# A change to a kernel

A Trainium2 kernel in raw Bass. Each change is traced through the code before it is run; then its result is given, and at the end why.

## The inputs

From the reference program:

~~~python
kernel_name = 'mk_xattn_ffn_d4_seqx_r8_f945d0'
~~~

The reference program's inputs, by name, type and shape:

~~~text
x: float32 [32, 128, 128]
ctx_768: float32 [32, 128, 96]
L0_xattn_Wv: float32 [64, 128]
L0_xattn_bv: float32 [64]
L0_xattn_Wt: float32 [64, 96]
L0_xattn_bt: float32 [64]
L0_ffn_router_w: float32 [8, 128]
L0_ffn_actor_w1: float32 [50, 128]
L0_ffn_actor_b1: float32 [50]
L0_ffn_actor_w2: float32 [6, 50]
L0_ffn_actor_b2: float32 [6]
L0_ffn_gate_w: float32 [8, 336, 128]
L0_ffn_up_w: float32 [8, 336, 128]
L0_ffn_down_w: float32 [8, 128, 336]
L1_xattn_Wq: float32 [128, 128]
L1_xattn_bq: float32 [128]
L1_xattn_Wk: float32 [96, 128]
L1_xattn_bk: float32 [128]
L1_xattn_Wv: float32 [96, 128]
L1_xattn_bv: float32 [128]
L1_ffn_Wr: float32 [128, 8]
L1_ffn_W1: float32 [8, 128, 512]
L1_ffn_W2: float32 [8, 512, 128]
L2_xattn_Wq: float32 [128, 128]
L2_xattn_bq: float32 [128]
L2_xattn_Wk: float32 [96, 128]
L2_xattn_bk: float32 [128]
L2_xattn_Wv: float32 [96, 128]
L2_xattn_bv: float32 [128]
L2_xattn_Wo: float32 [128, 128]
L2_xattn_bo: float32 [128]
L2_ffn_gate_W: float32 [8, 128]
L2_ffn_w1_e: float32 [8, 128, 512]
L2_ffn_w3_e: float32 [8, 128, 512]
L2_ffn_w2_e: float32 [8, 512, 128]
L2_ffn_w1_s: float32 [8, 128, 64]
L2_ffn_w3_s: float32 [8, 128, 64]
L2_ffn_w2_s: float32 [8, 64, 128]
L3_xattn_Wq: float32 [128, 128]
L3_xattn_bq: float32 [128]
L3_xattn_Wk: float32 [128, 96]
L3_xattn_bk: float32 [128]
L3_xattn_Wv: float32 [128, 96]
L3_xattn_bv: float32 [128]
L3_xattn_Wo: float32 [128, 128]
L3_xattn_bo: float32 [128]
L3_ffn_Wr: float32 [128, 8]
L3_ffn_br: float32 [8]
L3_ffn_W1: float32 [8, 128, 256]
L3_ffn_b1: float32 [8, 256]
L3_ffn_W2: float32 [8, 256, 128]
L3_ffn_b2: float32 [8, 128]
~~~

## The kernel

This version passes the check below. Parts that the changes do not touch are left out, as marked.

~~~python
from contextlib import ExitStack
import concourse.bass as bass
from concourse import mybir
ALU = mybir.AluOpType
ACT = mybir.ActivationFunctionType
AX = mybir.AxisListType
F32 = mybir.dt.float32
U32 = mybir.dt.uint32
P = 128
GROUPS = 8
T = 4
N = T * P
C = 96
EXPERTS = 8
# ... lines 15 to 18 left out
ACTOR, MAX_K = 50, 6
# ... lines 20 to 22 left out
ROWS = [112, 128, 128, 128]
PER_UNIT = [3, 4, 4, 2]
UNITS = [8, 8, 9, 8]
GATED = [True, False, True, False]
CHUNKS = [a * b for a, b in zip(PER_UNIT, UNITS)]
LAG = 2
HRING = 4
BANKS = 4
TRIP = CHUNKS[0]
OVER = 4
# ... lines 33 to 39 left out
RING = 8
HIDDEN = {1: 512, 2: 512, 3: 256}
CLEARED = ROWS_D // P // T // 7
DEPTH = 3
BEHIND = RING + DEPTH
# ... lines 45 to 52 left out
SEGMENTS = [ROUTED[0], ROUTED[1], SHARED[0], ROUTED[2], SHARED[1], ROUTED[3], ROUTED[4], ROUTED[5], ROUTED[6]]
TILES = [tile for segment in SEGMENTS for tile in segment]
# ... lines 55 to 59 left out
CHAIN = [(K, g) for K in (2, 3) for g in range(GROUPS)]
# ... lines 61 to 68 left out
    def __init__(self, sem, per, credit=0, units=LAYERS + 1, reps=GROUPS):
        self.sem, self.credit = sem, credit
        self.per = [per] * units if isinstance(per, int) else list(per) + [0] * (units - len(per))
        self.base = [reps * sum(self.per[:L]) for L in range(units)]
    def at(self, layer, g, k):
        return g * self.per[layer] + (self.base[layer] + self.credit + k)
def build(nc, d, out):
    with ExitStack() as ctx:
# ... lines 77 to 80 left out
        def semaphore(name):
            return ctx.enter_context(nc.semaphore(name))
        signals = []
        def signal(name, per, credit=0, **counted):
            s = Signal(semaphore(name), per, credit, **counted)
            signals.append(s)
            return s
        x = sb("x", [P, GROUPS, T, P])
        const = sb("const", [P, 2 * P + 4 + 64 + MAX_K + 8 + 16 + MAX_TILES])
        ident = const[:, 0:P]
        head_mask = const[:, P:P + 4]
        before = const[:, P + 4:P + 68].rearrange("p (e j) -> p e j", j=EXPERTS)
        iota1 = const[:, P + 68:P + 68 + MAX_K]
        tail = const[:, P + 68 + MAX_K:]
        earlier = tail[:, 0:P]
# ... lines 96 to 103 left out
        wd = sb("wd0", [P, CHUNKS[0], P])
# ... lines 105 to 128 left out
        xnT = sb("xnT", [P, N])
        xnT2 = sb("xnT2", [P, N])
        x2T = sb("x2T", [P, 4, N])
        qT = sb("qT", [P, 2, N])
        kbd = sb("kbd", [P, 2, T, N])
# ... lines 134 to 139 stand in the diff
        sums = sb("sums", [P, 2, HEADS])
        rsum = sb("rsum", [P, 2, HEADS])
        rwide = sb("rwide", [P, 2, P])
        ao_sum = sb("ao_sum", [P, P])
        ao = sb("ao", [P, T, P])
        aoT = sb("aoT", [P, N])
        tmp, tmp1 = ao, probT[:, 3, :, :]
        front = w_tile[:, :, :].rearrange("p r w -> p (r w)")
        xn0 = front[:, 0:N].rearrange("p (t d) -> p t d", t=T)
# ... lines 149 to 154 stand in the diff
            first = own[:, at:at + size]
            if len(wide) == 2:
                first = first.rearrange("p (t e) -> p t e", t=T)
# ... lines 158 to 170 left out
        gates = sb("gates", [P, 2, T, EXPERTS])
# ... lines 172 to 204 left out
        hid = sb("hid", [P, HRING, N])
        tg = sb("tg", [P, 2, N])
        uc = sb("uc", [P, 2, N])
        ytmp = sb("ytmp", [P, 2, T, P])
        wg_flat, wu_flat, wd_flat = (w[:, :, :].rearrange("p c r -> p (c r)") for w in (wg, wu, wd))
        xs, ys = (w[:, 0:RING * P].rearrange("p (r d) -> p r d", r=RING) for w in (wg_flat, wu_flat))
        w_ring = [w_tile[:, k, :] for k in range(WFRONT)]
# ... lines 212 to 217 stand in the diff
        wts = {L: nc.dram_tensor(f"wt{L}", (4 * P + EXPERTS * P, WIDTH[L]), F32).ap() for L in (1, 2, 3)}
        up = [bank(f"up{i}") for i in range(BANKS)]
        Y = bank("Y")
        A, B, D = bank("A"), bank("B"), bank("D")
        Y4 = Y[:, :].rearrange("p (t d) -> p t d", t=T)
        A4 = A[:, :].rearrange("p (t d) -> p t d", t=T)
        B4 = B[:, :].rearrange("p (t d) -> p t d", t=T)
        D4 = D[:, :].rearrange("p (t d) -> p t d", t=T)
        G, U, X = up[0:3]
        X4 = X[:, :].rearrange("p (t d) -> p t d", t=T)
        scores_in = [A4, up[3][:, :].rearrange("p (t d) -> p t d", t=T)]
        YT = Y[:, 0:P]
# ... lines 230 to 238 left out
        alone = semaphore("alone")
# ... lines 240 to 285 left out
        gates_done = two_signals("gates_done", 1)
        act1_psum = signal("act1_psum", [1, 0, 0, 0])
        act1 = signal("act1", [2, 0, 0, 0])
# ... lines 289 to 291 left out
        g_ready = signal("g_ready", [CHUNKS[0]])
        u_ready = signal("u_ready", [CHUNKS[0]])
# ... lines 294 to 302 stand in the diff
        pos_done = signal("pos_done", [0, 1, 1, 1])
        scattered = signal("scattered", [0, 16 * 2 * T, 16 * 2 * T, 16 * 2 * T])
        gathered = [signal(f"gathered{s}", [0, 0, 16 * T, 16 * T]) for s in range(2)]
        gathered_last = [[semaphore(f"gathered_last{b}_{s}") for s in range(2)] for b in range(YRING)]
# ... lines 307 to 319 left out
        def up_bank(L, i, which=0):
            return 2 * (i % 2) + which, i // 2
        def in_trip(trip):
            turns = turns_of(0) if trip == GROUPS else []
            for s in range(TRIP + (OVER if trip == GROUPS else 0)):
                chunk = TRIP * trip + s if 0 <= trip < GROUPS else None
                group0 = trip + 1 if trip + 1 < GROUPS else None
                group1, s1 = (trip - 1, s) if s >= OVER else (trip - 2, s + TRIP)
                now = [turn for i, turn in enumerate(turns) if OVER - 1 + i * TRIP // len(turns) == s]
# ... lines 329 to 338 stand in the diff
            return [(inside(n - DEPTH), inside(n), inside(n - 1)) for n in range(a, b + DEPTH)]
        def slot_turns(S):
            out = []
            for k, (s0, s1) in SPAN.items():
                turns = turns_of(k)
                out += [turn for i, turn in enumerate(turns) if s0 + i * (s1 - s0) // len(turns) == S]
            half = (len(out) + 1) // 2
            return out[:half], out[half:]
        def around(S):
            n, r = divmod(S, PAIRS)
            group = lambda m: CHAIN[m] if 0 <= m < len(CHAIN) else None
            return group(n), group(n - 1), group(n + 1), r
        def stored_by_act(n):
            return n < FIRST[1] or n >= FIRST[7]
# ... lines 353 to 377 left out
        LN1, LN2 = 0, 1
        block = ctx.enter_context(nc.Block())
        @block.sync
        def _(sp):
# ... lines 382 to 398 left out
            sp.dma_start(wd[0:ROWS[0], :, :], d["wd0"]).then_inc(rest_loaded, 16)
            sp.dma_start(x[:, 1:GROUPS, :, :], d["x"][1:GROUPS].rearrange("g t p d -> p g t d")).then_inc(rest_loaded, 16)
# ... lines 401 to 409 left out
            def clear(k, a, b):
                rows = lists[k].rearrange("(p r a) d -> p r (a d)", p=P, a=T)
                for j in range(a, b):
                    sp.dma_start(rows[:, j * CLEARED:(j + 1) * CLEARED, :],
                                 zeros.unsqueeze(1).to_broadcast([P, CLEARED, N])).then_inc(zeroed[k], 16)
            def trip(g):
# ... lines 416 to 420 left out
                if 1 <= g < GROUPS:
# ... lines 422 to 426 left out
                if g == GROUPS - 1:
                    for k, name in enumerate(PARTS[2]):
# ... lines 429 to 435 stand in the diff
                        transfers(turns)
            def relay(g):
                for L in {1: [1], 3: [2], 5: [3]}.get(g, []):
                    n = HIDDEN[L] // P
                    by_row = wts[L].rearrange("(e p) w -> p e w", p=P)
                    for e0, e1 in ((0, EXPERTS), (EXPERTS, EXPERTS + 3)):
# ... lines 442 to 446 left out
                        if L == 3:
# ... lines 448 to 451 left out
                            sp.dma_start(by_row[:, e0:e1, B2_AT:B2_AT + P],
                                         d["b2_3"].rearrange("(e r) -> e r", r=P)[0:some, :].unsqueeze(0)
                                         .to_broadcast([P, some, P])).then_inc(relaid, 16)
# ... lines 455 to 458 left out
            def tile_row(n):
                _, u, j = TILES[n]
                return sp.value_load(table[0:1, u % 2, 1, j:j + 1], min_val=0, max_val=ROWS_D - P)
            row_of = {}
# ... lines 463 to 471 left out
            def load_weights(n):
# ... lines 473 to 477 left out
                if r >= WRING:
                    m = max(k for k in range(n) if ROUTED_NO[k] == r - WRING)
                    sp.wait_ge(tile_y_read if TILES[m][0] == 3 else tile_y, m + 1)
                sp.dma_start(w_ring[r % WRING][:, 0:WIDTH[L]], wts[L][bass.ds(e * P, P), :])\
                    .then_inc(wt_loaded[r % WRING], 16)
            def store_tile(n):
                r = ROUTED_NO[n]
                row = row_of.pop(n)
                sp.wait_ge(tile_y_read, n + 1)
                sp.dma_start(list_of(TILES[n][1])[bass.ds(row, P), :], ys[:, r % RING, :])\
                    .then_inc(y_stored[r % RING], 16)
            def transfers(turns):
                for down, rows, up_ in turns:
                    if rows is not None and TILES[rows][1] is not None:
# ... lines 492 to 500 stand in the diff
                            for n in range(FIRST[8], FIRST[8] + 4):
                                load_tile(n)
                                load_weights(n)
                        for n in range(up_ + 1 - BEHIND, up_ + 1):
                            if not stored_by_act(n):
                                store_tile(n)
            def slot(S):
                n, r = divmod(S, PAIRS)
                if S == SLOTS[0]:
                    sp.wait_ge(proj[1].sem, proj[1].at(1, GROUPS - 1, 3))
# ... lines 511 to 523 left out
            sp.wait_ge(out_done, 16 * GROUPS)
        W0_DMAS = 16 * (1 + 15 + 3)
        @block.tensor
        def _(pe):
# ... lines 528 to 531 left out
            def transpose_norm(K, g, w):
                pe.wait_ge(xn_done[K > 0][w].sem, xn_done[K > 0][w].at(K, g, 1))
                rows, to = ((xn2 if w == LN2 else xn) if K else xn0), (A, D, X, X)[K]
                for t in range(T):
                    mm = pe.transpose(to[:, t * P:(t + 1) * P], rows[:, t, :], ident)
                mm.then_inc(xnT_psum[K > 0][w].sem, 1)
# ... lines 538 to 542 left out
            def queries1(g):
                pe.wait_ge(xnT_done[1][LN1].sem, xnT_done[1][LN1].at(1, g, 1))
                pe.matmul(D[:, :], wq[:, 0, :], xnT[:, :], start=True, stop=True).then_inc(proj[1].sem, 1)
            def keys1(g):
                pe.wait_ge(ctx1_loaded, 16 * (g + 1))
                pe.wait_ge(proj_read[1].sem, proj_read[1].at(1, g, 1))
                pe.matmul(D[:, :], wk[:, 0, :], ctxT2[:, 1, :], start=True, stop=True).then_inc(proj[1].sem, 1)
            def values1(g):
                pe.wait_ge(proj_read[1].sem, proj_read[1].at(1, g, 2))
                for t in range(T):
                    mm = pe.matmul(D4[:, t, :], ctxT2[:, 1, t * P:(t + 1) * P], wv[:, 0, :], start=True, stop=True)
                mm.then_inc(proj[1].sem, 1)
            def cosine_products(K, g):
                pe.wait_ge(proj_read[K > 0].sem, proj_read[K > 0].at(K, g, 4))
                pe.sem_inc(alone, 1)
                for j, sq in ((0, vsq), (T, tsq)):
                    for t in range(T):
                        mm = pe.matmul(B[:, j + t:j + t + 1], sq[:, t * P:(t + 1) * P], ones[0:HID0, 0:1],
                                       start=True, stop=True)
                mm.then_inc(cos_psum.sem, 1)
                for t in range(T):
                    mm = pe.matmul(A4[:, t, :], vT[:, t * P:(t + 1) * P], tT[:, t * P:(t + 1) * P],
# ... lines 565 to 570 left out
            def scores1(g):
                pe.wait_ge(proj_read[1].sem, proj_read[1].at(1, g, 3))
                for t in range(T):
                    c = slice(t * P, (t + 1) * P)
                    mm = pe.matmul(D4[:, t, :], qT[:, 1, c], kT[:, c], start=True, stop=True)
                mm.then_inc(score.sem, 1)
            def transpose_probs1(g):
                pe.wait_ge(exp_done.sem, exp_done.at(1, g, 1))
                for t in range(T):
                    mm = pe.transpose(D4[:, t, :], prob[:, 2, t, :], ident)
                mm.then_inc(probT_psum.sem, 1)
# ... lines 582 to 593 left out
            def project_v(K, g):
                pe.wait_ge(kbd_done.sem, kbd_done.at(K, g, 1))
                for t in range(T):
                    mm = pe.matmul(X4[:, t, :], ctxT2[:, g % 2, t * P:(t + 1) * P], wv[:, K - 1, :], start=True, stop=True)
# ... lines 598 to 610 left out
            def transpose_probs(K, g, r, i):
# ... lines 612 to 614 left out
                for h in range(T):
                    mm = pe.transpose(B4[:, h, :], prob[:, q % 4, h, :], ident)
                mm.then_inc(probT_psum.sem, 1)
            def weigh_values(K, g, t):
# ... lines 619 to 622 left out
                for j in range(4):
                    cols = slice(32 * j, 32 * j + 32)
                    mm = pe.matmul(D[cols, :], va[:, g % 2, t, cols], probT[:, j, :, :].rearrange("p i q -> p (i q)"),
# ... lines 626 to 631 left out
            def project_out(K, g):
                pe.wait_ge(aoT_done.sem, aoT_done.at(K, g, T))
                for t in range(T):
                    mm = pe.matmul(X4[:, t, :], aoT[:, t * P:(t + 1) * P], wo[:, K - 2, :], start=True, stop=True)
                mm.then_inc(wo_done.sem, 1)
            def route(K, g):
# ... lines 638 to 641 left out
                for t in range(T):
                    mm = pe.matmul(to[:, t * EXPERTS:(t + 1) * EXPERTS], rows[:, t * P:(t + 1) * P], wr[:, K, :],
                                   start=True, stop=True)
                mm.then_inc(logits[K > 0].sem, 1)
            def places(K, g):
                pe.wait_ge(mask_done.sem, mask_done.at(K, g, 1))
                pe.sem_inc(alone, 1)
# ... lines 649 to 651 left out
                for t in range(T):
                    mm = pe.matmul(to[:, (t + 1) * EXPERTS:(T + 1) * EXPERTS].rearrange("p (u e) -> p u e", e=EXPERTS),
                                   ones[:, :], mask[:, t, :].unsqueeze(1).to_broadcast([P, T - t, EXPERTS]),
                                   start=False, stop=True, skip_group_check=True)
                mm.then_inc(place_psum.sem, 1)
            def actor_hidden(g):
                pe.wait_ge(x2T_done.sem, x2T_done.at(0, g, 1))
                pe.matmul(A[0:ACTOR, :], aw1[:, :], xnT0, start=True, stop=True).then_inc(act1_psum.sem, 1)
            def actor_logits(g):
                pe.wait_ge(act_dve.sem, act_dve.at(0, g, 2))
                pe.sem_inc(alone, 1)
                for t in range(T):
                    mm = pe.matmul(B[:, 64 + t * MAX_K:64 + (t + 1) * MAX_K], aa[:, t * P:(t + 1) * P],
                                   aw2[:, :], start=True, stop=True)
                mm.then_inc(act2_psum.sem, 1)
            def layer0(g, s):
                if s == 3:
                    transpose_norm(0, g, LN1)
                if s == 4:
                    project0(0, g)
                if s == 6:
# ... lines 673 to 699 stand in the diff
                if s == 19:
                    route(1, g)
                if s == 22:
                    places(1, g)
            def up_product(g, i):
                if i == 0:
                    pe.wait_ge(x2T_done.sem, x2T_done.at(0, g, 1))
                for which, w, ready in ((0, wg, g_ready), (1, wu, u_ready)):
                    b, turn = up_bank(0, i, which)
                    pe.wait_ge(up_read[b].sem, up_read[b].at(0, g, turn))
# ... lines 710 to 731 stand in the diff
                    if group1 is not None:
                        layer1(group1, s1)
            def transpose_rows(n):
                r = ROUTED_NO[n]
                if n == 0 or TILES[n - 1][1] != TILES[n][1]:
# ... lines 737 to 743 stand in the diff
                pe.transpose(XT, xs[:, r % RING, :], ident).then_inc(xsT_psum, 1)
            def tile_up(n):
                L, u, j = TILES[n]
                w = weights_of(n)
                if u is None:
# ... lines 749 to 764 left out
                for c in range(HIDDEN[L] // P):
                    mm = pe.matmul(bank_g[:, c * P:(c + 1) * P], w[:, c * P:(c + 1) * P], rows, start=True, stop=True)
                mm.then_inc(tile_g, 1)
                if L == 2:
                    pe.wait_ge(tile_h, n)
                    for c in range(HIDDEN[L] // P):
                        mm = pe.matmul(U[:, c * P:(c + 1) * P], w[:, HIDDEN[L] + c * P:HIDDEN[L] + (c + 1) * P], rows,
                                       start=True, stop=True)
                    mm.then_inc(tile_u, 1)
            def tile_down(n, turned):
# ... lines 775 to 781 left out
                for c in range(HIDDEN[L] // P):
                    mm = pe.matmul(YT, hT[:, n % 2, c * P:(c + 1) * P],
# ... lines 784 to 795 left out
            def slot(S):
                now, behind, ahead, r = around(S)
                last, _, _, rl = around(S - 1)
# ... lines 799 to 871 left out
        def _(act):
# ... lines 873 to 878 left out
            def evacuate_norm(K, g, w):
                act.wait_ge(xnT_psum[K > 0][w].sem, xnT_psum[K > 0][w].at(K, g, 1))
                rows, out_ = (A, D, X, X)[K], (xnT2 if w == LN2 else xnT)[:, :] if K else xnT0
                act.activation(out_, rows[:, :], ACT.Copy).then_inc(xnT_done[K > 0][w].sem, 1)
                if w == LN2 and K in (0, 2):
                    act.activation(x2T[:, g % 2 if K == 0 else g % 4, :], rows[:, :], ACT.Copy).then_inc(x2T_done.sem, 1)
# ... lines 885 to 892 left out
            def read_queries1(g):
                act.wait_ge(proj[1].sem, proj[1].at(1, g, 1))
                act.activation(qT[:, 1, :], D[:, :], ACT.Identity, bias=bqs[:, 0:1], scale=float(P) ** -0.5)\
                    .then_inc(proj_read[1].sem, 1)
            def read_keys1(g):
                act.wait_ge(proj[1].sem, proj[1].at(1, g, 2))
                act.activation(kT, D[:, :], ACT.Copy).then_inc(proj_read[1].sem, 1)
# ... lines 900 to 917 left out
            def read_values(K, g):
                act.wait_ge(proj[K > 0].sem, proj[K > 0].at(K, g, 3))
                act.activation(va[:, g % 2, :, :], X4[:, :, :], ACT.Copy).then_inc(proj_read[K > 0].sem, 1)
# ... lines 921 to 928 left out
            def evacuate_probs(K, g, r, i):
                act.wait_ge(probT_psum.sem, probT_psum.at(K, g, 2 * r + i + 1))
                act.activation(probT[:, (2 * r + i) % 4, :, :], B4[:, :, :], ACT.Copy).then_inc(probT_done.sem, 1)
# ... lines 932 to 934 left out
            def layer0(g, s):
                if s == 3:
                    evacuate_norm(0, g, LN1)
                if s == 4:
# ... lines 939 to 964 stand in the diff
                if s == 21:
                    exp_logits(1, g)
            def hidden(g, i):
                rows = ROWS[0]
                b, turn = up_bank(0, i)
                act.wait_ge(g_ready.sem, g_ready.at(0, g, i + 1))
# ... lines 971 to 983 stand in the diff
                        layer1(group1, s1)
                    tile_turns(turns)
            def tile_hidden(n):
                L = TILES[n][0]
# ... lines 988 to 997 left out
            def store_tile(n):
                _, u, j = TILES[n]
# ... lines 1000 to 1012 left out
            def slot(S):
                now, behind, ahead, r = around(S)
                last, _, _, rl = around(S - 1)
# ... lines 1016 to 1043 left out
            run(trip, slot, end, act)
        @block.vector
        def _(dve):
            dve.memset(ctxT2[C:C + 1, :, :], 1.0).then_inc(started, 1)
            dve.wait_ge(started, 2)
            dve.wait_ge(w_loaded, W0_DMAS)
# ... lines 1050 to 1058 stand in the diff
                    dve.wait_ge(resid[K > 0].sem, resid[K > 0].at(K, g, 1))
                dve.wait_ge(mom_done[K > 0][w].sem, mom_done[K > 0][w].at(K, g, 0))
                dve.sem_inc(alone, 1)
                for t in range(T):
                    ins = dve.bn_stats(stats[:, 2 * (K > 0) + w, t, :], x[:, g, t, :])
                ins.then_inc(stats_done[K > 0][w].sem, 1)
                dve.wait_ge(stats_done[K > 0][w].sem, stats_done[K > 0][w].at(K, g, 1))
                dve.sem_inc(alone, 1)
                for t in range(T):
                    ins = dve.bn_aggr(moments[:, 2 * (K > 0) + w, t, :], stats[:, 2 * (K > 0) + w, t, :])
                ins.then_inc(mom_done[K > 0][w].sem, 1)
# ... lines 1070 to 1078 left out
            def clamp_norms(g):
                dve.wait_ge(cos_psum.sem, cos_psum.at(0, g, 1))
                dve.tensor_scalar(norm2[:, :], B[:, 0:2 * T], NORM2_MIN, None, ALU.max).then_inc(norm_read.sem, 1)
            def cosines(g):
                dve.wait_ge(cos_psum.sem, cos_psum.at(0, g, 3))
                for t in range(T):
                    ins = dve.tensor_scalar(rden[:, t, :], B4[:, t, :], norm[:, t:t + 1], 1.0 / COS_EPS,
                                            ALU.mult, ALU.min)
                ins.then_inc(cos_dve.sem, 1)
                dve.wait_ge(cos_dve.sem, cos_dve.at(0, g, 1))
                dve.tensor_tensor(tmp[:, :, :], A4[:, :, :], rden, ALU.mult).then_inc(cos_dve.sem, 1)
            def add_cosines(g):
                dve.wait_ge(cos_dve.sem, cos_dve.at(0, g, 2))
                dve.tensor_tensor(x[:, g, :, :], x[:, g, :, :], tmp[:, :, :], ALU.add).then_inc(resid[0].sem, 1)
# ... lines 1093 to 1095 left out
            def evacuate_probs1(g):
                dve.wait_ge(probT_psum.sem, probT_psum.at(1, g, 1))
                dve.tensor_copy(probT[:, 2, :, :], D4[:, :, :]).then_inc(probT_done.sem, 1)
# ... lines 1099 to 1123 left out
            def divide_rows1(g):
                dve.wait_ge(av_done.sem, av_done.at(1, g, 1))
                dve.reciprocal(rsum[:, 0, 0:T], sums[:, 0, 0:T]).then_inc(rsum_done.sem, 1)
                dve.wait_ge(rsum_done.sem, rsum_done.at(1, g, 1))
                dve.tensor_tensor(tmp1, D4[:, :, :], rsum[:, 0, 0:T].unsqueeze(2).to_broadcast([P, T, P]),
                                  ALU.mult).then_inc(ao_done.sem, 1)
# ... lines 1130 to 1203 left out
            def find_rows(K, g):
                dve.wait_ge(place_psum.sem, place_psum.at(K, g, 1))
                wide, rows = [P, T, EXPERTS], D if K < 2 else X
                dve.tensor_tensor(place[:, :, :], rows[:, 0:T * EXPERTS].rearrange("p (t e) -> p t e", t=T),
                                  next_row[:, :].unsqueeze(1).to_broadcast(wide), ALU.add).then_inc(rstep.sem, 1)
                dve.wait_ge(rstep.sem, rstep.at(K, g, 1))
                dve.tensor_tensor(next_row[:, :], next_row[:, :], rows[:, T * EXPERTS:(T + 1) * EXPERTS], ALU.add)\
                    .then_inc(rstep.sem, 1)
                dve.wait_ge(gates_done[K > 0].sem, gates_done[K > 0].at(K, g, 1))
# ... lines 1213 to 1217 left out
                ins.then_inc(rstep.sem, 1)
                dve.wait_ge(rstep.sem, rstep.at(K, g, 3))
                dve.tensor_reduce(picked[:, :, :].rearrange("p s t -> p (s t)"),
                                  pick[:, :, :, :].rearrange("p s t e -> p (s t) e"), AX.X, ALU.add)\
                    .then_inc(rstep.sem, 1)
                dve.wait_ge(rstep.sem, rstep.at(K, g, 4))
                dve.tensor_copy(routes[:, g, :, :], picked[:, :, :])
                dve.tensor_copy(pos[:, g, :, :], picked[:, 0:2, :]).then_inc(pos_done.sem, 1)
            def combine(K, g, s):
# ... lines 1227 to 1232 left out
                for t in range(T):
                    ins = dve.scalar_tensor_tensor(out=x[:, g, t, :], in0=yg[g % YRING if K == 4 else 0][:, s, t, :],
                                                   scalar=routes[:, g, 2 + s, t:t + 1], in1=x[:, g, t, :],
                                                   op0=ALU.mult, op1=ALU.add)
                ins.then_inc((combined if s else cstep).sem, 1)
            def layer0(g, s):
                if s == 0:
                    norm_moments(0, g, LN1)
                if s == 2:
# ... lines 1242 to 1284 stand in the diff
                if s == 21:
                    rank_sum(1, g)
                if s == 22:
                    gate_finish(1, g)
                if s == 23:
                    find_rows(1, g)
            def hidden(g, i):
                rows, (b, turn) = ROWS[0], up_bank(0, i)
                dve.wait_ge(t_ready.sem, t_ready.at(0, g, i + 1))
# ... lines 1294 to 1319 stand in the diff
                def after(k):
                    dve.wait_ge(tstep.sem, tstep.at(u, 0, k))
# ... lines 1322 to 1326 left out
                dve.tensor_tensor(tcmp, filled[:, :].unsqueeze(2).to_broadcast(per_list),
                                  tile_start.unsqueeze(1).to_broadcast(per_list), ALU.is_gt).then_inc(tstep.sem, 1)
                after(2)
                dve.tensor_reduce(ntile[:, :], tcmp, AX.X, ALU.add).then_inc(tstep.sem, 1)
                after(3)
                dve.tensor_tensor(ncmp, ntile[:, :].unsqueeze(1).to_broadcast([P, EXPERTS, EXPERTS]),
                                  before, ALU.mult).then_inc(tstep.sem, 1)
                after(4)
                dve.tensor_reduce(tprev[:, :], ncmp, AX.X, ALU.add).then_inc(tstep.sem, 1)
                after(5)
                dve.tensor_tensor(tend[:, :], tprev[:, :], ntile[:, :], ALU.add).then_inc(tstep.sem, 1)
                after(6)
                dve.tensor_tensor(jcmp, iota_tile.unsqueeze(2).to_broadcast(per_tile),
                                  tend[:, :].unsqueeze(1).to_broadcast(per_tile), ALU.is_ge).then_inc(tstep.sem, 1)
                after(7)
                dve.tensor_tensor(jcmp2, jcmp, ntile[:, :].unsqueeze(1).to_broadcast(per_tile),
                                  ALU.mult).then_inc(tstep.sem, 1)
                after(8)
                dve.tensor_reduce(tile_e[:, :], jcmp, AX.X, ALU.add)
                dve.tensor_reduce(tile_o[:, :], jcmp2, AX.X, ALU.add).then_inc(tstep.sem, 1)
# ... lines 1347 to 1349 left out
                dve.scalar_tensor_tensor(out=tile_r[:, :], in0=tile_e[:, :], scalar=float(LIST // P),
                                         in1=tile_k[:, :], op0=ALU.mult, op1=ALU.add).then_inc(tstep.sem, 1)
# ... lines 1352 to 1391 left out
            def slot(S):
                now, behind, ahead, r = around(S)
                last, _, _, rl = around(S - 1)
                before_last, _, _, rb = around(S - 2)
# ... lines 1396 to 1439 left out
        def _(pool):
# ... lines 1441 to 1462 left out
            def count_before(K, g):
                full = [P, T, EXPERTS, EXPERTS]
                pool.wait_ge(compared[K > 0].sem, compared[K > 0].at(K, g, 1))
                pool.tensor_tensor(eq[K > 0][:, :, :, :], eq[K > 0][:, :, :, :], before.unsqueeze(1).to_broadcast(full),
                                   ALU.mult).then_inc(rank_pool[K > 0].sem, 1)
# ... lines 1468 to 1470 left out
            def scatter(K, g, some=range(2 * T)):
# ... lines 1472 to 1475 left out
                pool.sem_inc(alone, 1)
# ... lines 1477 to 1482 left out
            def gather(K, g, s):
# ... lines 1484 to 1487 left out
                pool.sem_inc(alone, 1)
# ... lines 1489 to 1493 left out
            def layer0(g, s):
                if s == 0:
# ... lines 1496 to 1514 stand in the diff
                if s >= TRIP:
                    scatter(1, g, range(2 * (s - TRIP), 2 * (s - TRIP) + 2))
            def add_bias(K, g):
                pool.wait_ge(xn_done[K > 0][LN1].sem, xn_done[K > 0][LN1].at(K, g, 1))
                pool.sem_inc(alone, 1)
                pool.tensor_tensor(x[:, g, :, :], x[:, g, :, :],
                                   bo[:, K - 2, :].unsqueeze(1).to_broadcast([P, T, P]), ALU.add)\
                    .then_inc(bo_done.sem, 1)
            def hidden(g, i):
                rows = ROWS[0]
                for which in (0, 1):
                    b, turn = up_bank(0, i, which)
# ... lines 1527 to 1547 stand in the diff
                now, behind, ahead, r = around(S)
                coming = around(S + PAIRS)[2]
# ... lines 1550 to 1552 left out
                if r == 2 and ahead:
                    inverse_deviation(*ahead, LN1)
                if r == 2 and behind:
                    inverse_deviation(*behind, LN2)
# ... lines 1557 to 1567 left out
def kernel(**inputs):
# ... lines 1569 to 1572 left out
    ident = np.eye(P, dtype=np.float32)
    head_mask = (np.arange(P)[:, None] // HD % 4 == np.arange(4)[None, :]).astype(np.float32)
    before = np.broadcast_to(np.tril(np.ones((EXPERTS, EXPERTS), np.float32), -1).reshape(1, 64), (P, 64))
# ... lines 1576 to 1622 left out
~~~

## The check

Each version is built for the chip and then run in the instruction-level simulator with its race detector on. The run must end, and the outputs must be finite and agree with the reference within bounds. A version can fail by a data race, a semaphore race, a deadlock, NaN or inf, wrong values, a read of memory that it has not written, or a refusal by the build. The simulator fills memory that was never written with NaN and refuses most reads of bytes that still belong to an earlier tile. The race detector takes semaphore waits and drains, with what follows from them, as order. Queue order serves between TensorE's matmuls and transposes, except in the row-tile case below; on another engine it does not order a compute instruction's write after an earlier compute instruction's read, whatever the distance. It also counts as data races, when nothing orders them, two engines on one PSUM bank and 32-partition quadrant, reads included; two matmuls from different row tiles of one tiling mode into one bank and quadrant; and two Pool instructions in which different Q7 cores both read or both write the same 16 partitions, the cores being counted from each operand's start partition. A wait on an engine's compute instruction covers its earlier compute instructions. Most reads of SBUF or PSUM bytes last written under another tensor's name are refused, padding included.

## Change 1, to the kernel above

~~~diff
--- before.py
+++ after.py
@@ -134,6 +134,8 @@
         kT = kbd[:, 1, 0, :]
         va = sb("va", [P, 2, T, P])
         val = kbd[:, 1, 1, :].rearrange("p (t d) -> p t d", t=T)
+        one_row = va[0:EXPERTS, :, :, :].rearrange("p k t d -> p (k t d)")[:, 0:EXPERTS * ROWS[0]]\
+            .rearrange("p (e r) -> p e r", e=EXPERTS)
         nmax = sb("nmax", [P, 2, T])
         prob = sb("prob", [P, 4, T, P])
         probT = sb("probT", [P, 4, T, P])
@@ -149,6 +151,8 @@
         xnT0 = front[:, N:2 * N]
         zeros = front[:, 2 * N:3 * N]
         own = front[:, 3 * N:5 * N]
+        wide_gates = front[0:ROWS[0], 5 * N:13 * N].rearrange("p (e n) -> p e n", e=EXPERTS)
+        gT = front[0:EXPERTS, 13 * N:14 * N]
         def gating(name, at, shape):
             wide = shape[1:]
             size = wide[0] * (wide[1] if len(wide) > 1 else 1) * (wide[2] if len(wide) > 2 else 1)
@@ -212,6 +216,7 @@
         w_ring += [w[:, RING * P:RING * P + WIDTH[2]] for w in (wg_flat, wu_flat)]
         w_ring += [wd_flat[:, k * WIDTH[2]:(k + 1) * WIDTH[2]] for k in range(2)]
         xsT = sb("xsT", [P, 2, P])
+        yT = ytmp[:, 0, :, :].rearrange("p t d -> p (t d)")
         yg = [ytmp, x2T[:, 0:2, :].rearrange("p s (t d) -> p s t d", t=T), x2T[:, 2:4, :].rearrange("p s (t d) -> p s t d", t=T)]
         hT = hid[:, 0:2, :]
         lists = [nc.dram_tensor(f"list{k}", (ROWS_D, P), F32).ap() for k in range(3)]
@@ -294,9 +299,11 @@
         t_ready = signal("t_ready", [CHUNKS[0]])
         up_read = [signal(f"up_read{b}", [CHUNKS[0] // 2], 1) for b in range(BANKS)]
         hid_ready = signal("hid_ready", [CHUNKS[0]], 2)
-        y_ready = signal("y_ready", [EXPERTS])
-        y_read = signal("y_read", [EXPERTS], 1)
-        x_added = signal("x_added", [EXPERTS], 1)
+        y_ready = signal("y_ready", [2])
+        y_read = signal("y_read", [1], 1)
+        x_added = signal("x_added", [1])
+        wide_psum = signal("wide_psum", [1 + EXPERTS])
+        wide_done = signal("wide_done", [1 + EXPERTS])
         mask_done = signal("mask_done", [0, 1, 1, 1])
         place_psum = signal("place_psum", [0, 1, 1, 1])
         rstep = signal("rstep", [0, 4, 4, 4])
@@ -329,10 +336,9 @@
                 yield s, chunk, group0, group1 if 0 <= group1 < GROUPS else None, s1, now
         def due(trip, s):
             n = TRIP * trip + s - LAG
-            last = TRIP * GROUPS
-            down = n if 0 <= n < last else None
-            e = n // PER_UNIT[0] - 1
-            return down, e if n % PER_UNIT[0] == 0 and 0 <= e < last // PER_UNIT[0] and n <= last else None
+            return n if 0 <= n < TRIP * GROUPS else None
+        def late(trip, s):
+            return (trip, TRIP + s) if 0 <= trip < GROUPS and s < LAG else (None, None)
         def turns_of(k):
             a, b = FIRST[k], FIRST[k + 1]
             inside = lambda n: n if a <= n < b else None
@@ -429,7 +435,7 @@
                         sp.dma_start(w_shared[:, k * HIDDEN[2]:(k + 1) * HIDDEN[2]].rearrange("p (c r) -> p c r", r=P),
                                      d[name][:, CHUNKS[2] - 4:CHUNKS[2], :]).then_inc(shared_loaded, 16)
                 if g == GROUPS:
-                    sp.wait_ge(y_ready.sem, y_ready.at(0, GROUPS - 1, EXPERTS))
+                    sp.wait_ge(y_ready.sem, y_ready.at(0, GROUPS - 1, 1))
                     for done in zeroed:
                         sp.wait_ge(done, 16 * 7)
                     for *_, turns in in_trip(g):
@@ -492,9 +498,7 @@
                         if rows not in row_of:
                             load_tile(rows)
                             load_weights(rows)
-                        if stored_by_act(rows):
-                            row_of[rows - BEHIND] = None
-                        elif TILES[rows][2] >= BEHIND:
+                        if TILES[rows][2] >= BEHIND and not stored_by_act(rows):
                             store_tile(rows - BEHIND)
                     if rows is None and up_ is not None and TILES[up_][1] is not None:
                         if up_ + 1 == FIRST[8]:
@@ -673,27 +677,32 @@
                     cosine_products(0, g)
                 if s == 8:
                     spread_norms(0, g)
-                if s == 14:
+                if s == 12:
                     transpose_norm(0, g, LN2)
-                if s == 15:
+                if s == 13:
                     route(0, g)
                     actor_hidden(g)
-                if s == 20:
+                if s == 18:
                     actor_logits(g)
+                if s == 21:
+                    turn_gates(g)
+                if s >= 22:
+                    for e in (2 * (s - 22), 2 * (s - 22) + 1):
+                        spread_gates(g, e)
             def layer1(g, s):
+                if s == 6:
+                    transpose_norm(1, g, LN1)
                 if s == 7:
-                    transpose_norm(1, g, LN1)
+                    queries1(g)
                 if s == 8:
-                    queries1(g)
+                    keys1(g)
                 if s == 9:
-                    keys1(g)
+                    values1(g)
                 if s == 10:
-                    values1(g)
-                if s == 11:
                     scores1(g)
+                if s == 12:
+                    transpose_probs1(g)
                 if s == 13:
-                    transpose_probs1(g)
-                if s == 14:
                     weigh_values1(g)
                 if s == 18:
                     transpose_norm(1, g, LN2)
@@ -710,22 +719,44 @@
                     pe.matmul(up[b][0:ROWS[0], :], w[:, i, :], x2T[:, g % 2, :], start=True, stop=True)\
                         .then_inc(ready.sem, 1)
             def down_product(g, i):
-                rows, e, c = ROWS[0], i // PER_UNIT[0], i % PER_UNIT[0]
+                rows = ROWS[0]
                 pe.wait_ge(hid_ready.sem, hid_ready.at(0, g, i + 1))
-                if c == 0:
-                    pe.wait_ge(y_read.sem, y_read.at(0, g, e))
-                for t in range(T):
-                    mm = pe.matmul(Y4[:, t, :], hid[0:rows, i % HRING, t * P:(t + 1) * P], wd[0:rows, i, :],
-                                   start=(c == 0 and t == 0), stop=(c == PER_UNIT[0] - 1), skip_group_check=True)
-                if c == PER_UNIT[0] - 1:
+                if i == 0:
+                    pe.wait_ge(y_read.sem, y_read.at(0, g, 0))
+                mm = pe.matmul(Y[:, :], wd[0:rows, i, :], hid[0:rows, i % HRING, :],
+                               start=(i == 0), stop=(i == CHUNKS[0] - 1))
+                if i == CHUNKS[0] - 1:
                     mm.then_inc(y_ready.sem, 1)
+            def turn_sum(g):
+                pe.wait_ge(y_read.sem, y_read.at(0, g, 1))
+                for t in range(T):
+                    mm = pe.transpose(D4[:, t, :], yT[:, t * P:(t + 1) * P], ident)
+                mm.then_inc(y_ready.sem, 1)
+            def turn_gates(g):
+                pe.wait_ge(gates_done[0].sem, gates_done[0].at(0, g, 1))
+                pe.wait_ge(act1.sem, act1.at(0, g, 1))
+                for t in range(T):
+                    mm = pe.transpose(A[0:EXPERTS, t * P:(t + 1) * P], gates[:, g % 2, t, :], ident)
+                mm.then_inc(wide_psum.sem, 1)
+            def spread_gates(g, e):
+                if e < 2:
+                    pe.wait_ge(wide_done.sem, wide_done.at(0, g, 1))
+                else:
+                    pe.wait_ge(wide_done.sem, wide_done.at(0, g, e))
+                pe.matmul((A, B)[e % 2][0:ROWS[0], :], one_row[:, e, :], gT, start=True, stop=True)\
+                    .then_inc(wide_psum.sem, 1)
             def trip(g):
                 for s, chunk, group0, group1, s1, turns in in_trip(g):
                     if chunk is not None:
                         up_product(g, s)
-                    down, _ = due(g, s)
+                    down = due(g, s)
                     if down is not None:
                         down_product(*divmod(down, TRIP))
+                    group, sl = late(g, s)
+                    if group is not None:
+                        layer0(group, sl)
+                    if g > 0 and s == LAG:
+                        turn_sum(g - 1)
                     tile_turns(turns)
                     if group0 is not None:
                         layer0(group0, s)
@@ -737,7 +768,7 @@
                     if n:
                         pe.wait_ge(tile_y_read, n)
                     else:
-                        pe.wait_ge(y_read.sem, y_read.at(0, GROUPS - 1, EXPERTS))
+                        pe.wait_ge(y_read.sem, y_read.at(0, GROUPS - 1, 1))
                 else:
                     pe.wait_ge(xsT_done, r)
                 pe.wait_ge(xs_loaded[r % RING], 16 * (r // RING + 1))
@@ -939,26 +970,37 @@
                     read_rows0(g)
                 if s == 5:
                     read_context0(g)
-                if s == 14:
+                if s == 12:
                     evacuate_norm(0, g, LN2)
-                if s == 15:
+                if s == 13:
                     act.wait_ge(act1_psum.sem, act1_psum.at(0, g, 1))
                     act.activation(ay, A[0:ACTOR, :], ACT.Identity, bias=ab1[:, 0:1]).then_inc(act1.sem, 1)
-                if s == 17:
+                if s == 15:
                     exp_logits(0, g)
-                if s == 18:
+                if s == 16:
                     act.wait_ge(act_pool.sem, act_pool.at(0, g, 2))
                     act.activation(ath, ay2, ACT.Tanh, scale=GELU_A).then_inc(act1.sem, 1)
+                if s == 21:
+                    act.wait_ge(wide_psum.sem, wide_psum.at(0, g, 1))
+                    act.activation(gT, A[0:EXPERTS, :], ACT.Copy).then_inc(wide_done.sem, 1)
+                if s >= 22:
+                    for e in (2 * (s - 22), 2 * (s - 22) + 1):
+                        act.wait_ge(wide_psum.sem, wide_psum.at(0, g, e + 2))
+                        act.activation(wide_gates[:, e, :], (A, B)[e % 2][0:ROWS[0], :], ACT.Copy)\
+                            .then_inc(wide_done.sem, 1)
+            def evacuate_sum(g):
+                act.wait_ge(y_ready.sem, y_ready.at(0, g, 1))
+                act.activation(yT, Y[:, :], ACT.Copy).then_inc(y_read.sem, 1)
             def layer1(g, s):
+                if s == 6:
+                    evacuate_norm(1, g, LN1)
                 if s == 7:
-                    evacuate_norm(1, g, LN1)
+                    read_queries1(g)
                 if s == 8:
-                    read_queries1(g)
+                    read_keys1(g)
                 if s == 9:
-                    read_keys1(g)
-                if s == 10:
                     read_values1(g)
-                if s == 12:
+                if s == 11:
                     exponentials1(g)
                 if s == 18:
                     evacuate_norm(1, g, LN2)
@@ -971,13 +1013,15 @@
                 act.wait_ge(hid_ready.sem, hid_ready.at(0, g, i - 1))
                 act.activation(tg[0:rows, i % 2, :], up[b][0:rows, :], ACT.Tanh, scale=0.5)\
                     .then_inc(t_ready.sem, 1)
-                b, turn = up_bank(0, i, 1)
-                act.wait_ge(u_ready.sem, u_ready.at(0, g, i + 1))
-                act.activation(uc[0:rows, i % 2, :], up[b][0:rows, :], ACT.Copy).then_inc(up_read[b].sem, 1)
             def trip(g):
                 for s, chunk, group0, group1, s1, turns in in_trip(g):
                     if chunk is not None:
                         hidden(g, s)
+                    group, sl = late(g, s)
+                    if group is not None:
+                        layer0(group, sl)
+                    if g > 0 and s == LAG - 1:
+                        evacuate_sum(g - 1)
                     if group0 is not None:
                         layer0(group0, s)
                     if group1 is not None:
@@ -1050,9 +1094,10 @@
             dve.wait_ge(x_loaded, 16)
             dve.wait_ge(consts, 4)
             dve.tensor_copy(next_row[:, :], list_start)
+            dve.tensor_copy(one_row, ident[0:EXPERTS, 0:EXPERTS].unsqueeze(2).to_broadcast([EXPERTS, EXPERTS, ROWS[0]]))
             def norm_moments(K, g, w):
                 if w == LN1 and K == 1:
-                    dve.wait_ge(x_added.sem, x_added.at(0, g, EXPERTS))
+                    dve.wait_ge(x_added.sem, x_added.at(0, g, 1))
                 if w == LN1 and K > 1:
                     dve.wait_ge(combined.sem, combined.at(K, g, 1))
                 if w == LN2:
@@ -1242,43 +1287,42 @@
                     normalize(0, g, LN1)
                 if s == 6:
                     clamp_norms(g)
+                if s == 8:
+                    cosines(g)
                 if s == 9:
-                    cosines(g)
-                if s == 10:
                     add_cosines(g)
+                    norm_moments(0, g, LN2)
                 if s == 11:
-                    norm_moments(0, g, LN2)
-                if s == 13:
                     normalize(0, g, LN2)
-                if s == 16:
+                if s == 14:
                     gate_start(0, g)
-                if s == 17:
+                if s == 15:
                     rank_sum(0, g)
                     dve.wait_ge(act_pool.sem, act_pool.at(0, g, 1))
                     dve.tensor_scalar(ay2, ay2, GELU_C, 1.0, ALU.mult, ALU.add).then_inc(act_dve.sem, 1)
-                if s == 19:
+                if s == 17:
                     dve.wait_ge(act1.sem, act1.at(0, g, 2))
                     dve.scalar_tensor_tensor(out=aa, in0=ath, scalar=1.0, in1=ay, op0=ALU.add, op1=ALU.mult)\
                         .then_inc(act_dve.sem, 1)
-                if s == 21:
+                if s == 19:
                     find_k(0, g)
-                if s == 22:
+                if s == 20:
                     gate_finish(0, g)
             def layer1(g, s):
-                if s == 4:
+                if s == 3:
                     norm_moments(1, g, LN1)
-                if s == 6:
+                if s == 5:
                     normalize(1, g, LN1)
-                if s == 11:
+                if s == 10:
                     score_max1(g)
+                if s == 12:
+                    evacuate_probs1(g)
                 if s == 13:
-                    evacuate_probs1(g)
+                    divide_rows1(g)
                 if s == 14:
-                    divide_rows1(g)
-                if s == 15:
                     add_attention1(g)
                     norm_moments(1, g, LN2)
-                if s == 17:
+                if s == 16:
                     normalize(1, g, LN2)
                 if s == 20:
                     gate_start(1, g)
@@ -1294,26 +1338,27 @@
                 dve.scalar_tensor_tensor(out=tg[0:rows, i % 2, :], in0=tg[0:rows, i % 2, :], scalar=1.0,
                                          in1=up[b][0:rows, :], op0=ALU.add, op1=ALU.mult)\
                     .then_inc(up_read[b].sem, 1)
-            def weigh_expert(g, e):
-                if e == 0:
-                    dve.wait_ge(gates_done[0].sem, gates_done[0].at(0, g, 1))
-                dve.wait_ge(y_ready.sem, y_ready.at(0, g, e + 1))
-                dve.wait_ge(x_added.sem, x_added.at(0, g, max(e - 1, 0)))
-                dve.tensor_tensor(ytmp[:, e % 2, :, :], Y4[:, :, :],
-                                  gates[:, g % 2, :, e].unsqueeze(2).to_broadcast([P, T, P]), ALU.mult)\
-                    .then_inc(y_read.sem, 1)
+                b, turn = up_bank(0, i, 1)
+                dve.wait_ge(u_ready.sem, u_ready.at(0, g, i + 1))
+                dve.wait_ge(wide_done.sem, wide_done.at(0, g, i // PER_UNIT[0] + 2))
+                dve.tensor_tensor(uc[0:rows, i % 2, :], up[b][0:rows, :], wide_gates[:, i // PER_UNIT[0], :], ALU.mult)\
+                    .then_inc(up_read[b].sem, 1)
+            def add_sum(g):
+                dve.wait_ge(y_ready.sem, y_ready.at(0, g, 2))
+                dve.tensor_tensor(x[:, g, :, :], x[:, g, :, :], D4[:, :, :], ALU.add).then_inc(x_added.sem, 1)
             def trip(g):
                 if g == STEPS + 1:
                     make_table(0)
                 for s, chunk, group0, group1, s1, turns in in_trip(g):
-                    _, expert = due(g, s)
-                    if expert is not None:
-                        weigh_expert(*divmod(expert, EXPERTS))
                     if chunk is not None:
                         hidden(g, s)
+                    if g > 0 and s == LAG:
+                        add_sum(g - 1)
                     tile_turns(turns)
                     if group0 is not None:
                         layer0(group0, s)
+                    if g > 0 and s == OVER - 1:
+                        layer1(g - 1, s)
                     if group1 is not None:
                         layer1(group1, s1)
             def make_table(u):
@@ -1496,19 +1541,19 @@
                     inverse_deviation(0, g, LN1)
                 if s == 6:
                     norms(0, g)
-                if s == 11:
+                if s == 9:
                     inverse_deviation(0, g, LN2)
-                if s == 16:
+                if s == 14:
                     count_before(0, g)
                     pool.wait_ge(act1.sem, act1.at(0, g, 1))
                     pool.tensor_tensor(ay2, ay, ay, ALU.mult).then_inc(act_pool.sem, 1)
-                if s == 17:
+                if s == 15:
                     pool.wait_ge(act_dve.sem, act_dve.at(0, g, 1))
                     pool.tensor_tensor(ay2, ay2, ay, ALU.mult).then_inc(act_pool.sem, 1)
             def layer1(g, s):
-                if s == 4:
+                if s == 3:
                     inverse_deviation(1, g, LN1)
-                if s == 15:
+                if s == 14:
                     inverse_deviation(1, g, LN2)
                 if s == 20:
                     count_before(1, g)
@@ -1527,21 +1572,14 @@
                     pool.wait_ge(up_read[b].sem, up_read[b].at(0, g, turn + 1))
                 pool.tensor_tensor(hid[0:rows, i % HRING, :], tg[0:rows, i % 2, :], uc[0:rows, i % 2, :],
                                    ALU.mult).then_inc(hid_ready.sem, 1)
-            def add_expert(g, e):
-                pool.wait_ge(y_read.sem, y_read.at(0, g, e + 1))
-                pool.wait_ge(x_added.sem, x_added.at(0, g, e))
-                pool.sem_inc(alone, 1)
-                pool.tensor_tensor(x[:, g, :, :], x[:, g, :, :], ytmp[:, e % 2, :, :], ALU.add)\
-                    .then_inc(x_added.sem, 1)
             def trip(g):
                 for s, chunk, group0, group1, s1, _ in in_trip(g):
-                    _, expert = due(g, s)
-                    if expert is not None:
-                        add_expert(*divmod(expert, EXPERTS))
                     if chunk is not None:
                         hidden(g, s)
                     if group0 is not None:
                         layer0(group0, s)
+                    if g > 0 and s == OVER - 1:
+                        layer1(g - 1, s)
                     if group1 is not None:
                         layer1(group1, s1)
             def slot(S):
~~~

### Trace

1. The hunks, in order.
- `one_row`: 8 partitions of `va`, 896 of 1024 elements.
- `wide_gates` (112 partitions) and `gT` (8 partitions): new views of `w_tile`.
- `yT`: half of `ytmp`.
- Semaphores: `y_ready` 2 per group, `y_read` 1 with credit 1, `x_added` 1 without credit, new `wide_psum` and `wide_done` with 9 each.
- `due` loses its expert; `late` adds layer-0 steps 24 and 25.
- SP: one `y_ready` wait moves, and the `row_of[...] = None` line goes.
- PE: steps shift; `turn_gates` and `spread_gates` use A and B; `down_product` keeps one group in Y; `turn_sum` uses D.
- ACT: shifts, the gate copies and `evacuate_sum`; the `uc` copy goes.
- DVE: `one_row`, shifts, the gated `uc` product and `add_sum`; `weigh_expert` goes.
- Pool: shifts; `add_expert` goes.

2. `one_row`. DVE writes `ident[p,e]` over 112 columns, so `one_row[:, e, :].T @ gT` copies row e of `gT` to 112 partitions. Shapes: 8x112 stationary, 8x512 moving, one 2 KiB bank. Does PE read it before the write lands? The copy has no increment, but PE first passes waits on `xn_done`, which later DVE work leads to, and a wait covers earlier instructions. Closed. `va` is overwritten only by `read_values(K, g)`, behind `proj` from later PE work.

3. Gate counts. For group g, `gT` is count 9g+1 and expert e is 9g+e+2. DVE waits `wide_done.at(0, g, i // PER_UNIT[0] + 2)`: chunk 0 needs 9g+2, chunk 23 needs 9g+9. Steps 22 and 23 make e=0..3 in the previous trip; `late` makes e=4..7 at s=0 and 1, before chunks 12..23. Trip -1 supplies group 0. The counts agree.

4. Is `wide_gates` overwritten while group g still uses it? Group g+1's e=0..3 follow `gates_done`, after DVE's `gate_finish` at s=20, which follows `hidden(g,20)`; chunks 0..11 are read by then. For e=6 and 7 at trip g+1, s=1, ACT has first run `hidden(g+1,1)`, whose `hid_ready.at(0,g+1,0)` means 24(g+1) products, chunk 23 of group g included. For e=4 and 5 the earlier waits suffice, as chunk 17 precedes step 20. Closed.

5. Banks A and B. `spread_gates` e≥2 waits `wide_done.at(0,g,e)`, which is the copy of e-2, so the same bank has been read. The last two copies (A for e=6, B for e=7) have no such follower. The next A write is `transpose_norm(0, g+1, LN1)` at s=3. Its `xn_done` comes from DVE `normalize` at s=2, after `hidden(g,2)` waited `t_ready` for tanh 2, which ACT issues after both copies. Closed, trip 0 included.

6. `uc` and `up`. DVE now writes `uc[i%2]` after `t_ready(i+1)`; ACT had waited `hid_ready.at(0,g,i-1)`, so Pool has finished chunk i-2. The product has one PSUM input and one SBUF input, both starting at partition 0, which is legal. Pool waits both `up_read` semaphores, now both incremented by DVE. Closed.

7. Y and `yT`. The 24 matmuls accumulate into one bank, start only at i=0, with `y_read.at(0,g,0)` = 1+g, met by g evacuations plus the credit. ACT evacuates group g-1 at trip g, s=1; PE's first product of group g is at s=2. `yT` is rewritten only after the next `y_ready`, which follows the earlier transposes on PE. No cycle: the last down product of group g-1 (n = 24g-1) falls at s=1.

8. Bank D. `turn_sum(g-1)` writes D at trip g, s=2, behind only `pe.wait_ge(y_read.sem, y_read.at(0, g, 1))`. Who read D last? `find_rows(1, g-2)` on DVE at trip g-1, s=23: `rows = D if K < 2 else X`. Is that read ordered before the transposes? For g=1..7, PE's `up_product(g,2)` at the same step comes first and waits `up_read[0].at(0,g,1)` = 12g+2, chunk 0 of group g, which DVE issues after that `find_rows`. Ordered in those trips.

9. The last trip, g=8. `chunk` is None for every s, so there is no `up_product`. DVE in trip 7, s=23 runs `hidden(7,23)`, then `layer1(6,23)`, which is `find_rows(1,6)` with two reads of D. PE in trip 8 runs `down_product(7,22)` at s=0, `down_product(7,23)` at s=1, and `turn_sum(7)` at s=2. The down products wait `hid_ready` up to chunk 23; Pool made that after `up_read` of chunk 23, and DVE issued those before `find_rows(1,6)`. `evacuate_sum(7)` waits only `y_ready.at(0,7,1)`, PE's own product. So the chain into `turn_sum(7)` reaches DVE only before its D reads.

10. Could another wait close it? `late(8, s)` gives None, `group0` is None, `tile_turns` start at s=3 (`OVER - 1`), and PE's `layer1(6,24)` and `(6,25)` have no branch. DVE's signals after the reads are `rstep` (its own) and `pos_done` (for the scatter); neither leads to this PE wait. ACT in trip 8 has no chunk and no layer-1 work before s=1. Nothing orders PE's write to D after DVE's read. It is also one bank with all four quadrants on two engines, which the Trainium skill's PSUM page says needs a semaphore guard by bank and quadrant.

11. The rest. `add_sum(7)` at s=2 waits `y_ready` 16 and precedes `norm_moments(1,7)` through `x_added` 8. SP waits `y_ready` 15, the last product of group 7, before loading over `front`. The deleted `row_of[...] = None` concerns values held by lines left out; nothing printed shows what it frees. The size of `w_tile` against 14N is also left out.

12. Ranking. The certain fault is the unordered pair on D in trip 8: `find_rows(1,6)` reads and `turn_sum(7)` writes. It depends on missing order, not timing, so the race detector should report it. The unseen register and size questions rank below it. Forecast: a data race on PSUM bank D.

Verdict before the run: it fails with a data race (chance of passing: 14 in 100).

### Result

The version failed with a data race.

~~~text
PsumBankConflict: PSUM bank conflict (core 0): PE WRITE(D) and the earlier DVE READ(D) both use PSUM bank 7, partitions 0-31, and nothing orders them: the earlier instruction is DVE instruction #1145 and engine PE is only synchronized with DVE instructions through #1143.
Prior Instruction I-24181 : DVE TensorTensor wait:S[rstep]>=25 out=[dt.float32@next_row_set:[[8, 128], [1, 8]]] in=[dt.float32@next_row_set:[[8, 128], [1, 8]], dt.float32@D_set+32:[[512, 128], [1, 8]]] op=AluOpType.add  update:S[rstep]++1
Current Instruction I-8794 :  PE Matmult wait:S[y_read]>=9 out=[dt.float32@D_set:[[512, 128], [1, 128]]] in=[dt.float32@const_set:[[394, 128], [1, 128]], dt.float32@ytmp_set:[[1024, 128], [1, 128]]] start_tensor_calc=True stop_tensor_calc=True is_transpose=True tile_size=(128, 128) tile_position=(0, 0) 
~~~

## Trying a fix

Step 9 found it: DVE #1145, waiting `rstep` 25 = 4*6+1, is `find_rows(1,6)` updating `next_row`; PE's `y_read` 9 = 1+7+1 is `turn_sum(7)`. PE is ordered only through #1143. `turn_sum` needs `pos_done.at(1, g - 1, 1)`, incremented after both D reads.

~~~diff
--- before.py
+++ after.py
@@ -730,4 +730,5 @@
             def turn_sum(g):
                 pe.wait_ge(y_read.sem, y_read.at(0, g, 1))
+                pe.wait_ge(pos_done.sem, pos_done.at(1, g - 1, 1))
                 for t in range(T):
                     mm = pe.transpose(D4[:, t, :], yT[:, t * P:(t + 1) * P], ident)
~~~

For group 7 the wait asks for 7, reached after `find_rows(1,6)`; for group 0 it asks for 0. No cycle appears: `places(1,6)` precedes `turn_sum(7)` on PE. The next `pos_done` increment follows `turn_sum` through `add_sum` and `norm_moments`, so no semaphore race arises. The main risk is a second fault in the later layers, including the reuse of `ytmp` and `va` and the removed `row_of` line. Chance of passing: 77 in 100.

The patched version passed the check.

The run confirms that the `D` pair is ordered and that nothing else in the check fails; the patched version was not run on a chip. The wait cures the fault. It asks for slightly more than the pair needs: in trip 8 `turn_sum(7)` also waits for the rest of `find_rows(1,6)`, so that overlap is given up. For groups 1 to 6 `up_product` already gives the order. No other printed place needs mending.

## Why change 1 failed

The deciding rule is stated by the check and by the Trainium skill's PSUM page: two engines that use one bank and quadrant need an order between them. Before the change, the next printed write of `D` after `find_rows(1, g - 1)` was `transpose_norm(1, g, LN1)`, which waits for `xn_done`, a signal that follows later DVE work.

A run on a chip could go wrong: the PSUM page gives collision errors and wrong reads on overlap, and a late DVE would read transposed data as row counts. Not run on a chip.

The trace in hindsight. The forecast was right, and steps 9 and 10 decided it; both hold. Step 11 left two doubts that rest on unprinted lines, the dropped `row_of` entry and the size of `w_tile`. The patched version leaves both as they were in the failed version and passes, so the check finds no fault there. The trace called neither a second fault.

To carry over. When a change adds a write to a PSUM bank that another engine reads late in a pipelined loop, check the drain trip separately: a wait that came with the main loop's work may order the pair in every other trip and be absent there.
